# A change to a kernel

A Trainium2 kernel in Tile. Each change is traced through the code before it is run; then its result is given, and at the end why.

## The inputs

From the reference program:

~~~python
kernel_name = 'mk_adaln_ffn_d2_seqx_r4_0cfc04'
~~~

The reference program's inputs, by name, type and shape:

~~~text
x: float32 [128, 64, 512]
cond_2048: float32 [128, 512]
L0_cond_W_ih: float32 [512, 1536]
L0_cond_W_hh: float32 [512, 1536]
L0_cond_b_ih: float32 [1536]
L0_cond_b_hh: float32 [1536]
L0_ffn_weight: float32 [512, 512]
L0_ffn_bias: float32 [512]
L1_cond_b: float32 [512]
L1_ffn_gate_w: float32 [64, 512]
L1_ffn_w_gate: float32 [64, 512, 352]
L1_ffn_w_up: float32 [64, 512, 352]
L1_ffn_w_down: float32 [64, 352, 512]
L1_ffn_sw_gate: float32 [512, 704]
L1_ffn_sw_up: float32 [512, 704]
L1_ffn_sw_down: float32 [704, 512]
~~~

## The kernel

This version passes the check below.

~~~python
from contextlib import ExitStack
import concourse.bass as bass
import concourse.tile as tile
from concourse import mybir
from concourse.masks import make_identity
from concourse._compat import with_exitstack
F32 = mybir.dt.float32
BF16 = mybir.dt.bfloat16
I32 = mybir.dt.int32
F32R = mybir.dt.float32r
AF = mybir.ActivationFunctionType
ALU = mybir.AluOpType
AX = mybir.AxisListType
PSUM = bass.MemoryType.PSUM
DRAM = bass.MemoryType.DRAM
P = 128
B = 128
T = 64
D = 512
KD = D // P
NE = 64
TOPK = 6
CAP = 64
EI = 352
SI = 704
NT = B * T
NPAD = 64
TW = D + NE
DS = 32
NSL = D // 2 // DS
EPS = 1e-10
def expert_chunks():
    return [(c * P, min(P, EI - c * P)) for c in range((EI + P - 1) // P)]
@with_exitstack
def adaln_ffn_kernel(
    ctx: ExitStack,
    tc: tile.TileContext,
    x: bass.AP,
    xT: bass.AP,
    cond: bass.AP,
    taps: bass.AP,
    w_ih: bass.AP,
    w_hh: bass.AP,
    b_ih: bass.AP,
    b_hh: bass.AP,
    wfT: bass.AP,
    fbias: bass.AP,
    cbias: bass.AP,
    gateT: bass.AP,
    w_gate: bass.AP,
    w_up: bass.AP,
    w_down: bass.AP,
    sw_gate: bass.AP,
    sw_up: bass.AP,
    sw_down: bass.AP,
    out: bass.AP,
):
    nc = tc.nc
    dram = ctx.enter_context(tc.tile_pool(name="dram", bufs=1, space=DRAM))
    x1c = dram.tile([2 * NSL, T, B, DS], F32, name="x1c")
    tab = dram.tile([NT + NPAD, TW], F32, name="tab")
    tzd = dram.tile([2 * NSL, T, DS, T], F32, name="tzd")
    const = ctx.enter_context(tc.tile_pool(name="const", bufs=1))
    ident = const.tile([P, P], F32, name="ident")
    make_identity(nc, ident)
    cum = const.tile([P, T, NE], BF16, name="cum")
    cb = const.tile([P, D], F32, name="cb")
    nc.sync.dma_start(out=cb, in_=cbias.partition_broadcast(P))
    def load_rows(dst, src):
        nc.sync.dma_start(out=dst, in_=src.rearrange("(k p) n -> p k n", p=P))
    conv = ExitStack()
    cv = conv.enter_context(tc.tile_pool(name="cv", bufs=1, side="right"))
    cvx = conv.enter_context(tc.tile_pool(name="cvx", bufs=2, side="right"))
    tzs = []
    for i in range(2):
        tz = cv.tile([P, 2, DS, T], F32, name=f"tz{i}")
        for hf in range(2):
            nc.gpsimd.memset(tz[hf * T : (hf + 1) * T, 1 - hf], 0.0)
        tzs.append(tz)
    tab_t = tab[0:NT, :].rearrange("(b t) w -> t b w", t=T)
    out_t = out[0:NT, :].rearrange("(b t) d -> t b d", t=T)
    def toeplitz(q):
        i = nc.sync.dma_start(
            out=tzd[q],
            in_=bass.AP(taps.tensor, taps.offset + q * DS * 2 * T, [[1, T], [2 * T, DS], [1, T]]),
        )
        tc.keep_in_program_order(i)
    def load_toeplitz(sl):
        for hf in range(2):
            nc.sync.dma_start(
                out=tzs[sl % 2][hf * T : (hf + 1) * T, hf], in_=tzd[hf * NSL + sl]
            )
    with (
        tc.tile_pool(name="w0", bufs=1) as w0,
        tc.tile_pool(name="io0", bufs=3) as io0,
        tc.tile_pool(name="gi", bufs=2) as gip,
        tc.tile_pool(name="el0", bufs=2) as el0,
        tc.tile_pool(name="ps_gh", bufs=1, space=PSUM) as ps_gh,
        tc.tile_pool(name="ps_gi", bufs=2, space=PSUM) as ps_gi,
        tc.tile_pool(name="ps_f", bufs=1, space=PSUM) as ps_f,
        tc.tile_pool(name="ps_t0", bufs=2, space=PSUM) as ps_t0,
    ):
        zrow = w0.tile([NPAD, TW], F32, name="zrow")
        nc.gpsimd.memset(zrow, 0.0)
        nc.sync.dma_start(out=tab[NT : NT + NPAD, :], in_=zrow)
        nc.sync.dma_start(out=out[NT : NT + NPAD, :], in_=zrow[:, :D])
        xts, xns = {}, {}
        def load_x(t):
            xt = io0.tile([P, KD, B], F32, name="xt")
            nc.gpsimd.dma_start(out=xt, in_=xT[t])
            xn = io0.tile([P, D], F32, name="xn")
            nc.gpsimd.dma_start(out=xn, in_=x[:, t, :])
            xts[t], xns[t] = xt, xn
        h = el0.tile([P, D], F32, name="h")
        nc.sync.dma_start(out=h, in_=cond)
        load_x(0)
        wih = w0.tile([P, KD, 3 * D], F32, name="wih")
        load_rows(wih, w_ih)
        whh = w0.tile([P, KD, 3 * D], F32, name="whh")
        load_rows(whh, w_hh)
        bi = w0.tile([P, 3 * D], F32, name="bi")
        nc.sync.dma_start(out=bi, in_=b_ih.partition_broadcast(P))
        bh = w0.tile([P, 3 * D], F32, name="bh")
        nc.sync.dma_start(out=bh, in_=b_hh.partition_broadcast(P))
        nc.vector.tensor_add(bi[:, : 2 * D], bi[:, : 2 * D], bh[:, : 2 * D])
        fb = w0.tile([P, D], F32, name="fb")
        nc.sync.dma_start(out=fb, in_=fbias.partition_broadcast(P))
        wf = cvx.tile([P, B, DS], F32, name="xc").rearrange("p b e -> p (b e)")
        wf = wf[:, : KD * D].rearrange("p (k o) -> p k o", k=KD)
        load_rows(wf, wfT)
        ones = w0.tile([P, P], F32, name="ones")
        nc.gpsimd.memset(ones, 1.0)
        wfl = wf.rearrange("p k o -> p (k o)")
        part = w0.tile([P, T], F32, name="part")
        nc.vector.tensor_reduce(
            part, wfl.rearrange("p (a c) -> p a c", a=T), AX.X, ALU.add, apply_absolute_value=True
        )
        total = w0.tile([P, 1], F32, name="total")
        nc.vector.tensor_reduce(total, part, AX.X, ALU.add)
        ps_s = ps_f.tile([P, D], F32, name="psf")
        nc.tensor.matmul(ps_s[:, 0:1], ones, total, start=True, stop=True)
        scale = w0.tile([P, 1], F32, name="scale")
        nc.vector.tensor_scalar(scale, ps_s[:, 0:1], 1.0 / (D * D), None, ALU.mult)
        half = w0.tile([P, 1], F32, name="half")
        nc.vector.tensor_scalar(half, scale, EPS, 0.5, ALU.add, ALU.mult)
        nhalf = w0.tile([P, 1], F32, name="nhalf")
        nc.vector.tensor_scalar(nhalf, half, -1.0, None, ALU.mult)
        sgn = w0.tile([P, KD, D], F32R, name="sgn")
        for k in range(KD):
            neg = el0.tile([P, D], F32, name="r")
            nc.vector.tensor_scalar(neg, wf[:, k, :], nhalf, None, ALU.is_lt)
            nc.vector.scalar_tensor_tensor(sgn[:, k, :], wf[:, k, :], half, neg, ALU.is_gt, ALU.subtract)
        def input_gates(t):
            xt = xts.pop(t)
            g = gip.tile([P, 3 * D], F32, name="gi")
            for c in range(3):
                cols = slice(c * D, (c + 1) * D)
                ps = ps_gi.tile([P, D], F32, name="psgi")
                for k in range(KD):
                    nc.tensor.matmul(
                        ps, xt[:, k, :], wih[:, k, cols], start=(k == 0), stop=(k == KD - 1)
                    )
                nc.vector.tensor_add(g[:, cols], ps, bi[:, cols])
            return g
        def transposed(src):
            ps = ps_t0.tile([P, KD, B], F32, name="pst0")
            for k in range(KD):
                nc.tensor.transpose(ps[:, k, :], src[:, k * P : (k + 1) * P], ident)
            hT = el0.tile([P, KD, B], F32, name="hT")
            nc.scalar.copy(hT, ps)
            return hT
        def parts(hT):
            hi = el0.tile([P, KD, B], F32R, name="hhi")
            nc.scalar.copy(hi, hT)
            lo = el0.tile([P, KD, B], F32R, name="hlo")
            nc.vector.tensor_sub(lo, hT, hi)
            return hi, lo
        def ffn(t, pieces):
            xn = xns.pop(t)
            nc.gpsimd.tensor_add(xn, xn, fb)
            ps = ps_f.tile([P, D], F32, name="psf")
            for i, piece in enumerate(pieces):
                for k in range(KD):
                    nc.tensor.matmul(
                        ps,
                        piece[:, k, :],
                        sgn[:, k, :],
                        start=(i == 0 and k == 0),
                        stop=(i == 1 and k == KD - 1),
                    )
            x1 = io0.tile([P, D], F32, name="x1")
            nc.vector.scalar_tensor_tensor(x1, ps, scale, xn, ALU.mult, ALU.add)
            nc.sync.dma_start(out=out_t[t], in_=x1)
            nc.sync.dma_start(
                out=x1c[:, T - 1 - t, :, :].rearrange("q b e -> b q e"),
                in_=x1.rearrange("b (q e) -> b q e", e=DS),
            )
        hT = transposed(h)
        gi = input_gates(0)
        for t in range(T):
            if t + 1 < T:
                load_x(t + 1)
            if 2 <= t < 2 * NSL + 2:
                toeplitz(t - 2)
            ps_g = []
            for c in (0, 2, 1):
                ps = ps_gh.tile([P, D], F32, name=f"psgh{c}")
                for k in range(KD):
                    nc.tensor.matmul(
                        ps,
                        hT[:, k, :],
                        whh[:, k, c * D : (c + 1) * D],
                        start=(k == 0),
                        stop=(k == KD - 1),
                    )
                ps_g.append(ps)
            ps_r, ps_n, ps_z = ps_g
            r = el0.tile([P, D], F32, name="r")
            nc.vector.tensor_add(r, ps_r, gi[:, :D])
            nc.scalar.activation(r, r, AF.Sigmoid)
            n = el0.tile([P, D], F32, name="n")
            nc.vector.tensor_add(n, ps_n, bh[:, 2 * D :])
            nc.vector.tensor_mul(n, n, r)
            nc.vector.tensor_add(n, n, gi[:, 2 * D :])
            nc.scalar.activation(n, n, AF.Tanh)
            z = el0.tile([P, D], F32, name="z")
            nc.vector.tensor_add(z, ps_z, gi[:, D : 2 * D])
            nc.scalar.activation(z, z, AF.Sigmoid)
            h_new = el0.tile([P, D], F32, name="h")
            nc.vector.tensor_sub(h_new, h, n)
            nc.vector.tensor_mul(h_new, h_new, z)
            nc.vector.tensor_add(h_new, h_new, n)
            if t > 0:
                ffn(t - 1, pieces)
            if t + 1 < T:
                gi = input_gates(t + 1)
            h = h_new
            hT = transposed(h)
            pieces = parts(hT)
        ffn(T - 1, pieces)
    TH = T // 2
    hidp = [ctx.enter_context(tc.tile_pool(name="hid1", bufs=1))]
    hids = [None, hidp[0].tile([P, TH, D], F32, name="hid1")]
    first = ExitStack()
    hids[0] = first.enter_context(tc.tile_pool(name="hid0", bufs=1)).tile(
        [P, TH, D], F32, name="hid0"
    )
    def hid(t):
        return hids[t // TH][:, t % TH, :]
    cb_h = cb.rearrange("p (h d) -> p h d", h=2)
    with tc.tile_pool(name="ps_c", bufs=4, space=PSUM) as ps_c:
        for sl in range(NSL):
            load_toeplitz(sl)
            tz = tzs[sl % 2]
            xc = cvx.tile([P, B, DS], F32, name="xc")
            for hf in range(2):
                nc.sync.dma_start(out=xc[hf * T : (hf + 1) * T], in_=x1c[hf * NSL + sl])
            for g in range(DS // 4):
                ps = ps_c.tile([P, 4, 2, T], F32, name="psc")
                for j in range(4):
                    nc.tensor.matmul(
                        ps[:, j],
                        xc[:, :, g * 4 + j],
                        tz[:, :, g * 4 + j, :],
                        start=True,
                        stop=True,
                    )
                d = slice(sl * DS + g * 4, sl * DS + g * 4 + 4)
                for th in range(2):
                    nc.vector.tensor_tensor(
                        hids[th].rearrange("p t (h d) -> p t h d", h=2)[:, :, :, d],
                        ps[:, :, :, th * TH : (th + 1) * TH].rearrange("p j h t -> p t h j"),
                        cb_h[:, :, d].unsqueeze(1).to_broadcast([P, TH, 2, 4]),
                        ALU.add,
                    )
    conv.close()
    w1 = ctx.enter_context(tc.tile_pool(name="w1", bufs=1, side="right", reuse_waits="tile"))
    sh = ctx.enter_context(tc.tile_pool(name="sh", bufs=2, side="right"))
    ps_gu = ctx.enter_context(tc.tile_pool(name="ps_gu", bufs=2, space=PSUM))
    ps_y = ctx.enter_context(tc.tile_pool(name="ps_y", bufs=1, space=PSUM))
    gw = w1.tile([P, KD, NE], F32, name="gw")
    load_rows(gw, gateT)
    full = SI // P
    rest = SI - full * P
    swg = w1.tile([P, KD, full * P], F32, name="swg")
    load_rows(swg, sw_gate[:, : full * P])
    swu = w1.tile([P, KD, full * P], F32, name="swu")
    load_rows(swu, sw_up[:, : full * P])
    swr = w1.tile([P, KD, 2, rest], F32, name="swr")
    load_rows(swr[:, :, 0, :], sw_gate[:, full * P :])
    load_rows(swr[:, :, 1, :], sw_up[:, full * P :])
    swd = w1.tile([P, full, D], F32, name="swd")
    load_rows(swd, sw_down[: full * P, :])
    swdr = w1.tile([P, D], F32, name="swdr")
    for j in range(2):
        nc.sync.dma_start(out=swdr[j * rest : (j + 1) * rest, :], in_=sw_down[full * P :, :])
    NB = 2
    NI = T // NB
    def shared(i):
        t0 = i * NB
        th = t0 // TH
        rows = hids[th][:, t0 % TH : t0 % TH + NB, :].rearrange("p j (k b) -> p k j b", k=KD)
        aT = sh.tile([P, full, NB * P], F32, name="aT")
        for c in range(full):
            gu = ps_gu.tile([P, 2, NB * P], F32, name="gu")
            for w, sw in enumerate((swg, swu)):
                for k in range(KD):
                    nc.tensor.matmul(
                        gu[:, w, :],
                        sw[:, k, c * P : (c + 1) * P],
                        rows[:, k],
                        start=(k == 0),
                        stop=(k == KD - 1),
                    )
            sg = sh.tile([P, NB * P], F32, name="sg")
            nc.scalar.activation(sg, gu[:, 0, :], AF.Silu)
            nc.vector.tensor_mul(aT[:, c, :], sg, gu[:, 1, :])
            yield
        gu = ps_gu.tile([P, 2, NB * P], F32, name="gu")
        for k in range(KD):
            nc.tensor.matmul(
                gu[:, 0, :],
                swr[:, k].rearrange("p w n -> p (w n)"),
                rows[:, k],
                start=(k == 0),
                stop=(k == KD - 1),
            )
        sg = sh.tile([P, NB * P], F32, name="sg")
        nc.scalar.activation(sg[rest:], gu[:rest, 0, :], AF.Silu)
        aTr = sh.tile([P, P], F32, name="aTr")
        for j in range(NB):
            cols = slice(j * P, (j + 1) * P)
            nc.vector.tensor_mul(
                aTr[j * rest : (j + 1) * rest], sg[rest:, cols], gu[rest:, 0, cols]
            )
        ys = [ps_y.tile([P, D], F32, name=f"y{j}") for j in range(NB)]
        for j in range(NB):
            for c in range(full):
                nc.tensor.matmul(
                    ys[j],
                    aT[:, c, j * P : (j + 1) * P],
                    swd[:, c, :],
                    start=(c == 0),
                    stop=False,
                )
            yield
        for j in range(NB):
            half_ = slice(j * rest, (j + 1) * rest)
            nc.tensor.matmul(ys[j], aTr[half_], swdr[half_], start=False, stop=True)
        for j in range(NB):
            nc.vector.tensor_copy(hid(t0 + j), ys[j])
        yield
    def add_shared(i):
        for t in range(i * NB, i * NB + NB):
            nc.gpsimd.dma_start(out=out_t[t], in_=hid(t), accum_op=ALU.add)
    with (
        tc.tile_pool(name="sm", bufs=3) as sm,
        tc.tile_pool(name="ps_t1", bufs=2, space=PSUM) as ps_t1,
        tc.tile_pool(name="ps_l", bufs=2, space=PSUM) as ps_l,
    ):
        def route(t):
            ps = ps_t1.tile([P, KD, P], F32, name="pst1")
            for k in range(KD):
                nc.tensor.transpose(ps[:, k, :], hid(t)[:, k * P : (k + 1) * P], ident)
            hT = hid(t).rearrange("p (k b) -> p k b", k=KD)
            nc.vector.tensor_copy(hT, ps)
            lg = ps_l.tile([P, NE], F32, name="lg")
            for k in range(KD):
                nc.tensor.matmul(lg, hT[:, k, :], gw[:, k, :], start=(k == 0), stop=(k == KD - 1))
            nmax = sm.tile([P, 1], F32, name="nmax")
            nc.vector.tensor_reduce(nmax, lg, AX.X, ALU.max, negate=True)
            sc = sm.tile([P, NE + 2], F32, name="sc")
            nc.gpsimd.memset(sc[:, NE:], -1.0)
            ssum = sm.tile([P, 1], F32, name="ssum")
            nc.scalar.activation(sc[:, :NE], lg, AF.Exp, bias=nmax, accum_out=ssum)
            nc.vector.reciprocal(ssum, ssum)
            nc.vector.tensor_scalar(sc[:, :NE], sc[:, :NE], ssum, None, ALU.mult)
            nc.sync.dma_start(out=tab_t[t, :, D:], in_=sc[:, :NE])
            top = sm.tile([P, 8], F32, name="top")
            nc.vector.max(top, sc[:, :NE])
            nc.vector.memset(top[:, TOPK:], -1.0)
            rep = sm.tile([P, NE + 2], F32, name="rep")
            nc.vector.match_replace(rep, top, sc, -5.0)
            if t % TH == 0:
                nc.vector.tensor_scalar(cum[:, t, :], rep[:, :NE], -5.0, None, ALU.is_equal)
            else:
                nc.vector.scalar_tensor_tensor(
                    cum[:, t, :], rep[:, :NE], -5.0, cum[:, t - 1, :], ALU.is_equal, ALU.add
                )
        def put_rows(i):
            for t in (i * NB, i * NB + 1, TH + i * NB, TH + i * NB + 1):
                nc.sync.dma_start(out=tab_t[t, :, :D], in_=hid(t))
        put_rows(0)
        for i in range(NI // 2):
            if i + 1 < NI // 2:
                put_rows(i + 1)
            for t in range(i * NB, i * NB + NB):
                route(t)
            pieces = shared(i)
            next(pieces)
            for t in range(TH + i * NB, TH + i * NB + NB):
                route(t)
                next(pieces)
            for _ in pieces:
                pass
            add_shared(i)
        nc.vector.tensor_tensor(
            cum[:, TH:, :],
            cum[:, TH:, :],
            cum[:, TH - 1, :].unsqueeze(1).to_broadcast([P, TH, NE]),
            ALU.add,
        )
    first.close()
    slots = ctx.enter_context(tc.tile_pool(name="slots", bufs=1, reuse_waits="tile"))
    wex = ctx.enter_context(tc.tile_pool(name="wex", bufs=3, reuse_waits="tile"))
    ech = expert_chunks()
    efull = EI // P
    n_last = EI - efull * P
    def load_expert(e):
        wg = wex.tile([P, KD, EI], F32, name="wg")
        load_rows(wg, w_gate[e])
        wu = wex.tile([P, KD, EI], F32, name="wu")
        load_rows(wu, w_up[e])
        wd = wex.tile([P, len(ech), D], F32, name="wd")
        load_rows(wd[:, :efull, :], w_down[e, : efull * P, :])
        nc.sync.dma_start(out=wd[:n_last, efull, :], in_=w_down[e, efull * P :, :])
        return wg, wu, wd
    weights = {e: load_expert(e) for e in range(3)}
    NPAIR = NE // 2
    QB = 7
    NB_ = (NPAIR + QB - 1) // QB
    W = T + 2
    idxp = slots.tile([P, NPAIR], I32, name="idxp")
    idxo = slots.tile([CAP, NPAIR], I32, name="idxo")
    with (
        tc.tile_pool(name="cnt", bufs=1, reuse_waits="tile") as cn,
        tc.tile_pool(name="oh", bufs=2, reuse_waits="tile") as ohp,
        tc.tile_pool(name="le", bufs=2, reuse_waits="tile") as lep,
        tc.tile_pool(name="ps_b", bufs=1, space=PSUM) as ps_bp,
        tc.tile_pool(name="ps_n", bufs=3, space=PSUM) as ps_n,
    ):
        before = cn.tile([P, P], BF16, name="before")
        nc.gpsimd.memset(before, 1.0)
        nc.gpsimd.affine_select(
            out=before,
            in_=before,
            compare_op=ALU.is_gt,
            fill=0.0,
            base=0,
            pattern=[[1, P]],
            channel_multiplier=-1,
        )
        ci = cn.tile([P, 1], I32, name="ci")
        nc.gpsimd.iota(ci, pattern=[[0, 1]], base=0, channel_multiplier=1)
        bf = cn.tile([P, 1], F32, name="bf")
        nc.vector.tensor_copy(bf, ci)
        cf = cn.tile([P, 1], F32, name="cf")
        nc.vector.tensor_copy(cf, bf)
        nc.vector.tensor_scalar(cf[CAP:], cf[CAP:], float(CAP), None, ALU.subtract)
        c2i = cn.tile([P, CAP], I32, name="c2i")
        nc.gpsimd.iota(c2i, pattern=[[2, CAP]], base=0, channel_multiplier=0)
        c2 = cn.tile([P, CAP], BF16, name="c2")
        nc.vector.tensor_copy(c2, c2i)
        ps_b = ps_bp.tile([P, NE], F32, name="psb")
        nc.tensor.matmul(ps_b, before, cum[:, T - 1, :], start=True, stop=True)
        carry = cn.tile([P, NE], BF16, name="carry")
        nc.vector.tensor_scalar(carry, ps_b, float(CAP + 1), None, ALU.min)
        nrow = cn.tile([P, NE], BF16, name="nrow")
        nc.vector.tensor_copy(nrow, cum[:, T - 1, :])
        shift = cn.tile([P, NE], F32, name="shift")
        nc.vector.scalar_tensor_tensor(shift, carry, -2.0, nrow, ALU.mult, ALU.subtract)
        shiftb = cn.tile([P, NE], BF16, name="shiftb")
        nc.vector.tensor_scalar(shiftb, shift, 1.0, None, ALU.add)
        pos = cn.tile([P, W, NE], BF16, name="pos")
        nc.vector.tensor_tensor(
            pos[:, :T, :], cum, carry.unsqueeze(1).to_broadcast([P, T, NE]), ALU.add
        )
        nc.vector.memset(pos[:, T, :], 0.0)
        nc.vector.tensor_scalar(pos[:, T, :], pos[:, T, :], bf, None, ALU.add)
        nc.vector.memset(pos[:, T + 1, :], 1.0)
        cnt = cn.tile([P, NPAIR], F32, name="cnt")
        row = cn.tile([P, NPAIR], F32, name="row")
        one = cn.tile([P, NPAIR], F32, name="one")
        for g in range(NB_):
            q0, nq = g * QB, min(QB, NPAIR - g * QB)
            ex_ = slice(2 * q0, 2 * (q0 + nq))
            ne = 2 * nq
            far = ohp.tile([P, 2 * QB, CAP], BF16, name="far")
            nc.vector.tensor_tensor(
                far[:, :ne],
                shiftb[:, ex_].unsqueeze(2).to_broadcast([P, ne, CAP]),
                c2.unsqueeze(1).to_broadcast([P, ne, CAP]),
                ALU.add,
            )
            inrow = ohp.tile([P, 2 * QB, CAP], BF16, name="inrow")
            nc.scalar.activation(far[:, :ne], far[:, :ne], AF.Abs)
            nc.vector.tensor_tensor(
                inrow[:, :ne],
                far[:, :ne],
                nrow[:, ex_].unsqueeze(2).to_broadcast([P, ne, CAP]),
                ALU.is_lt,
            )
            found = ps_n.tile([P, QB, W], F32, name="found")
            for q in range(nq):
                for j in range(2):
                    nc.tensor.matmul(
                        found[j * CAP : (j + 1) * CAP, q, :],
                        inrow[:, 2 * q + j, :],
                        pos[:, :, 2 * (q0 + q) + j],
                        start=True,
                        stop=True,
                    )
            le = lep.tile([P, QB, T], F32, name="le")
            nc.vector.tensor_scalar(le[:, :nq], found[:, :nq, :T], cf, None, ALU.is_le)
            nc.vector.tensor_reduce(cnt[:, q0 : q0 + nq], le[:, :nq], AX.X, ALU.add)
            nc.vector.tensor_copy(row[:, q0 : q0 + nq], found[:, :nq, T])
            nc.vector.tensor_copy(one[:, q0 : q0 + nq], found[:, :nq, T + 1])
        nc.vector.scalar_tensor_tensor(cnt, row, float(T), cnt, ALU.mult, ALU.add)
        past = cn.tile([P, 1], F32, name="past")
        nc.vector.tensor_scalar(past, cf, float(NT - T), None, ALU.add)
        nc.vector.tensor_scalar(one, one, 1.0, past, ALU.subtract, ALU.mult)
        nc.vector.tensor_sub(cnt, cnt, one)
        nc.vector.tensor_copy(idxp, cnt)
        nc.vector.tensor_copy(idxo, idxp[CAP:, :])
    gat = ctx.enter_context(tc.tile_pool(name="gat", bufs=3, reuse_waits="tile"))
    ex = ctx.enter_context(tc.tile_pool(name="ex", bufs=2, reuse_waits="tile"))
    ps_t2 = ctx.enter_context(tc.tile_pool(name="ps_t2", bufs=1, space=PSUM))
    ps_g2 = ctx.enter_context(tc.tile_pool(name="ps_g2", bufs=1, space=PSUM))
    ps_y2 = ctx.enter_context(tc.tile_pool(name="ps_y2", bufs=1, space=PSUM))
    def gather(q):
        rows = gat.tile([P, TW], F32, name="rows")
        nc.gpsimd.indirect_dma_start(
            out=rows,
            out_offset=None,
            in_=tab,
            in_offset=bass.IndirectOffsetOnAxis(ap=idxp[:, q : q + 1], axis=0),
        )
        return rows
    halves = [slice(j * CAP, (j + 1) * CAP) for j in range(2)]
    gathered = {0: gather(0), 1: gather(1)}
    def expert_pair(q):
        for e in (2 * q + 3, 2 * q + 4):
            if e < NE:
                weights[e] = load_expert(e)
        if q + 2 < NPAIR:
            gathered[q + 2] = gather(q + 2)
        rows = gathered.pop(q)
        ws = [weights.pop(2 * q + j) for j in range(2)]
        rw = ex.tile([P, 1], F32, name="rw")
        for j in range(2):
            nc.vector.tensor_copy(rw[halves[j]], rows[halves[j], D + 2 * q + j : D + 2 * q + j + 1])
        ps = ps_t2.tile([P, KD, P], F32, name="pst2")
        for k in range(KD):
            nc.tensor.transpose(ps[:, k, :], rows[:, k * P : (k + 1) * P], ident)
        xeT = ex.tile([P, KD, P], F32, name="xeT")
        nc.vector.tensor_copy(xeT, ps)
        yield
        pg = ps_g2.tile([P, EI], F32, name="pg")
        pu = ps_g2.tile([P, EI], F32, name="pu")
        for which, acc in ((0, pg), (1, pu)):
            for k in range(KD):
                for j in range(2):
                    nc.tensor.matmul(
                        acc[halves[j]],
                        xeT[:, k, halves[j]],
                        ws[j][which][:, k, :],
                        start=(k == 0),
                        stop=(k == KD - 1),
                    )
        a = ex.tile([P, EI], F32, name="a")
        nc.scalar.activation(a, pg, AF.Silu)
        nc.vector.scalar_tensor_tensor(a, a, rw, pu, ALU.mult, ALU.mult)
        yield
        ps = ps_t2.tile([P, KD, P], F32, name="pst2")
        for c, (i0, n) in enumerate(ech):
            nc.tensor.transpose(ps[:n, c, :], a[:, i0 : i0 + n], ident)
        aeT = ex.tile([P, len(ech), P], F32, name="aeT")
        nc.vector.tensor_copy(aeT[:, :efull, :], ps[:, :efull, :])
        nc.vector.tensor_copy(aeT[:n_last, efull, :], ps[:n_last, efull, :])
        yield
        py = ps_y2.tile([P, D], F32, name="py")
        for c, (i0, n) in enumerate(ech):
            for j in range(2):
                nc.tensor.matmul(
                    py[halves[j]],
                    aeT[:n, c, halves[j]],
                    ws[j][2][:n, c, :],
                    start=(c == 0),
                    stop=(c == len(ech) - 1),
                )
        ys = ex.tile([P, D], F32, name="ys")
        nc.scalar.copy(ys, py)
        for j in range(2):
            nc.gpsimd.indirect_dma_start(
                out=out,
                out_offset=bass.IndirectOffsetOnAxis(
                    ap=(idxp[:CAP] if j == 0 else idxo)[:, q : q + 1], axis=0
                ),
                in_=ys[halves[j]],
                in_offset=None,
                compute_op=ALU.add,
            )
        yield
    def experts():
        for q in range(NPAIR):
            yield from expert_pair(q)
    routed = experts()
    SPREAD = 13
    slot = due = 0
    for i in range(NI // 2, NI):
        n = i - NI // 2
        for _ in shared(i):
            slot += 1
            while due < 4 * NPAIR and due * 8 * SPREAD < slot * 4 * NPAIR:
                next(routed)
                due += 1
        if n == SPREAD - 1:
            for p in range(NI // 2, i + 1):
                add_shared(p)
        elif n >= SPREAD:
            add_shared(i)
def kernel(**inputs):
    import numpy as np
    import concourse.bacc as bacc
    from concourse.bass_utils import run_bass_kernel_spmd
    def arr(a):
        return np.ascontiguousarray(np.asarray(a))
    x = np.asarray(inputs["x"])
    cond = np.asarray(inputs["cond_2048"])
    taps = np.zeros((D, 2 * T), cond.dtype)
    taps[:, T - 1 : 2 * T - 1] = cond[: B - T - 1 : -1].T
    ins = {
        "x": arr(x),
        "xT": arr(x.transpose(1, 2, 0).reshape(T, KD, P, B).transpose(0, 2, 1, 3)),
        "cond": arr(cond),
        "taps": taps,
        "w_ih": arr(inputs["L0_cond_W_ih"]),
        "w_hh": arr(inputs["L0_cond_W_hh"]),
        "b_ih": arr(inputs["L0_cond_b_ih"]),
        "b_hh": arr(inputs["L0_cond_b_hh"]),
        "wfT": arr(np.asarray(inputs["L0_ffn_weight"]).T),
        "fbias": arr(inputs["L0_ffn_bias"]),
        "cbias": arr(inputs["L1_cond_b"]),
        "gateT": arr(np.asarray(inputs["L1_ffn_gate_w"]).T),
        "w_gate": arr(inputs["L1_ffn_w_gate"]),
        "w_up": arr(inputs["L1_ffn_w_up"]),
        "w_down": arr(inputs["L1_ffn_w_down"]),
        "sw_gate": arr(inputs["L1_ffn_sw_gate"]),
        "sw_up": arr(inputs["L1_ffn_sw_up"]),
        "sw_down": arr(inputs["L1_ffn_sw_down"]),
    }
    nc = bacc.Bacc("TRN2", target_bir_lowering=False, num_devices=1)
    arrays, args = {}, []
    for name, a in ins.items():
        arrays[f"in_{name}_dram"] = a
        args.append(
            nc.dram_tensor(
                f"in_{name}_dram", a.shape, mybir.dt.from_np(a.dtype), kind="ExternalInput"
            ).ap()
        )
    args.append(nc.dram_tensor("out_0_dram", (NT + NPAD, D), F32, kind="ExternalOutput").ap())
    with tile.TileContext(nc) as tc:
        adaln_ffn_kernel(tc, *args)
    r = run_bass_kernel_spmd(nc, [arrays], core_ids=[0])
    return r.results[0]["out_0_dram"][:NT].reshape(B, T, D)
~~~

## The check

Each version is built for the chip and then run in the instruction-level simulator with its race detector on. The run must end, and the outputs must be finite and agree with the reference within bounds. A version can fail by a data race, a semaphore race, a deadlock, NaN or inf, wrong values, a read of memory that it has not written, or a refusal by the build. The simulator fills memory that was never written with NaN and refuses most reads of bytes that still belong to an earlier tile. Tile gives a tile its slot at its first write; tiles of one tag take their slots in the order in which the code first writes them, while other ready work may be reordered; a deadlock over slots is found when the kernel is built. The race detector takes semaphore waits and drains, with what follows from them, as order. Queue order serves between TensorE's matmuls and transposes, except in the row-tile case below; on another engine it does not order a compute instruction's write after an earlier compute instruction's read, whatever the distance. It also counts as data races, when nothing orders them, two engines on one PSUM bank and 32-partition quadrant, reads included; two matmuls from different row tiles of one tiling mode into one bank and quadrant; and two Pool instructions in which different Q7 cores both read or both write the same 16 partitions, the cores being counted from each operand's start partition. A wait on an engine's compute instruction covers its earlier compute instructions. Most reads of SBUF or PSUM bytes last written under another tensor's name are refused, padding included.

## Change 1, to the kernel above

~~~diff
--- before.py
+++ after.py
@@ -63,20 +63,22 @@
     const = ctx.enter_context(tc.tile_pool(name="const", bufs=1))
     ident = const.tile([P, P], F32, name="ident")
     make_identity(nc, ident)
-    cum = const.tile([P, T, NE], BF16, name="cum")
     cb = const.tile([P, D], F32, name="cb")
     nc.sync.dma_start(out=cb, in_=cbias.partition_broadcast(P))
     def load_rows(dst, src):
         nc.sync.dma_start(out=dst, in_=src.rearrange("(k p) n -> p k n", p=P))
     conv = ExitStack()
-    cv = conv.enter_context(tc.tile_pool(name="cv", bufs=1, side="right"))
-    cvx = conv.enter_context(tc.tile_pool(name="cvx", bufs=2, side="right"))
-    tzs = []
-    for i in range(2):
+    tzs, xcs = [], []
+    def conv_buffers(i):
+        cv = conv.enter_context(
+            tc.tile_pool(name=f"cv{i}", bufs=1, side="right", reuse_waits="tile")
+        )
         tz = cv.tile([P, 2, DS, T], F32, name=f"tz{i}")
         for hf in range(2):
             nc.gpsimd.memset(tz[hf * T : (hf + 1) * T, 1 - hf], 0.0)
         tzs.append(tz)
+        xcs.append(cv.tile([P, B, DS], F32, name=f"xc{i}"))
+    conv_buffers(0)
     tab_t = tab[0:NT, :].rearrange("(b t) w -> t b w", t=T)
     out_t = out[0:NT, :].rearrange("(b t) d -> t b d", t=T)
     def toeplitz(q):
@@ -90,46 +92,82 @@
             nc.sync.dma_start(
                 out=tzs[sl % 2][hf * T : (hf + 1) * T, hf], in_=tzd[hf * NSL + sl]
             )
+    HK = KD // 2
+    HD = D // 2
     with (
+        tc.tile_pool(name="io0", bufs=3) as io0,
+        tc.tile_pool(name="xp", bufs=2) as xpp,
+        tc.tile_pool(name="gi", bufs=9) as gip,
+        tc.tile_pool(name="gt", bufs=2) as gtp,
+        tc.tile_pool(name="el0", bufs=2) as el0,
         tc.tile_pool(name="w0", bufs=1) as w0,
-        tc.tile_pool(name="io0", bufs=3) as io0,
-        tc.tile_pool(name="gi", bufs=2) as gip,
-        tc.tile_pool(name="el0", bufs=2) as el0,
         tc.tile_pool(name="ps_gh", bufs=1, space=PSUM) as ps_gh,
-        tc.tile_pool(name="ps_gi", bufs=2, space=PSUM) as ps_gi,
+        tc.tile_pool(name="ps_gi", bufs=1, space=PSUM) as ps_gi,
         tc.tile_pool(name="ps_f", bufs=1, space=PSUM) as ps_f,
-        tc.tile_pool(name="ps_t0", bufs=2, space=PSUM) as ps_t0,
     ):
+        xps, xns = {}, {}
+        def load_pair(t):
+            xp = xpp.tile([P, 2, KD, B], F32, name="xp")
+            nc.gpsimd.dma_start(out=xp, in_=xT[t : t + 2].rearrange("t p k b -> p t k b"))
+            xps[t] = xp
+        def load_x(t):
+            xn = io0.tile([P, D], F32, name="xn")
+            nc.gpsimd.dma_start(out=xn, in_=x[:, t, :])
+            xns[t] = xn
+        load_pair(0)
+        h = el0.tile([P, D], F32, name="h")
+        wih = [w0.tile([P, KD, D], F32, name=f"wih{c}") for c in range(3)]
+        whh = [w0.tile([P, KD, D], F32, name=f"whh{c}") for c in range(3)]
+        bi = w0.tile([P, 3 * D], F32, name="bi")
+        bhn = w0.tile([P, D], F32, name="bhn")
+        fb = w0.tile([P, D], F32, name="fb")
+        xc0 = xcs[0].rearrange("p b e -> p (b e)")
+        bir = xc0[:1, KD * D : (KD + 3) * D]
+        nc.sync.dma_start(out=bir, in_=b_ih.unsqueeze(0))
+        bhr = tzs[0].rearrange("p h c t -> p (h c t)")[:1, : 3 * D]
+        nc.sync.dma_start(out=bhr, in_=b_hh.unsqueeze(0))
+        cols = [slice(c * D, (c + 1) * D) for c in range(3)]
+        load_rows(wih[0], w_ih[:, cols[0]])
+        nc.sync.dma_start(out=h, in_=cond)
+        load_rows(wih[2], w_ih[:, cols[2]])
+        load_pair(2)
+        load_rows(wih[1], w_ih[:, cols[1]])
+        for c in (0, 2, 1):
+            load_rows(whh[c], w_hh[:, cols[c]])
+        nc.sync.dma_start(out=fb, in_=fbias.partition_broadcast(P))
+        nc.sync.dma_start(out=cb, in_=cbias.partition_broadcast(P))
         zrow = w0.tile([NPAD, TW], F32, name="zrow")
         nc.gpsimd.memset(zrow, 0.0)
         nc.sync.dma_start(out=tab[NT : NT + NPAD, :], in_=zrow)
         nc.sync.dma_start(out=out[NT : NT + NPAD, :], in_=zrow[:, :D])
-        xts, xns = {}, {}
-        def load_x(t):
-            xt = io0.tile([P, KD, B], F32, name="xt")
-            nc.gpsimd.dma_start(out=xt, in_=xT[t])
-            xn = io0.tile([P, D], F32, name="xn")
-            nc.gpsimd.dma_start(out=xn, in_=x[:, t, :])
-            xts[t], xns[t] = xt, xn
-        h = el0.tile([P, D], F32, name="h")
-        nc.sync.dma_start(out=h, in_=cond)
-        load_x(0)
-        wih = w0.tile([P, KD, 3 * D], F32, name="wih")
-        load_rows(wih, w_ih)
-        whh = w0.tile([P, KD, 3 * D], F32, name="whh")
-        load_rows(whh, w_hh)
-        bi = w0.tile([P, 3 * D], F32, name="bi")
-        nc.sync.dma_start(out=bi, in_=b_ih.partition_broadcast(P))
-        bh = w0.tile([P, 3 * D], F32, name="bh")
-        nc.sync.dma_start(out=bh, in_=b_hh.partition_broadcast(P))
-        nc.vector.tensor_add(bi[:, : 2 * D], bi[:, : 2 * D], bh[:, : 2 * D])
-        fb = w0.tile([P, D], F32, name="fb")
-        nc.sync.dma_start(out=fb, in_=fbias.partition_broadcast(P))
-        wf = cvx.tile([P, B, DS], F32, name="xc").rearrange("p b e -> p (b e)")
-        wf = wf[:, : KD * D].rearrange("p (k o) -> p k o", k=KD)
+        ones = w0.tile([P, P], F32, name="ones")
+        nc.vector.memset(ones, 1.0)
+        def spread(dst, rows):
+            ps = ps_f.tile([P, D], F32, name="psf")
+            for i, row in enumerate(rows):
+                nc.tensor.matmul(
+                    ps, ones[:1, :], row, start=(i == 0), stop=(i == len(rows) - 1)
+                )
+            nc.scalar.copy(dst, ps)
+        spread(bi[:, cols[0]], [bir[:, cols[0]], bhr[:, cols[0]]])
+        spread(bi[:, cols[2]], [bir[:, cols[2]]])
+        spread(bi[:, cols[1]], [bir[:, cols[1]], bhr[:, cols[1]]])
+        spread(bhn, [bhr[:, cols[2]]])
+        wsum = {}
+        for c in (0, 2, 1):
+            w = wih[c]
+            w11, w12 = w[:, :HK, :HD], w[:, :HK, HD:]
+            w21, w22 = w[:, HK:, :HD], w[:, HK:, HD:]
+            t1 = w0.tile([P, HK, HD], F32, name=f"t1{c}")
+            nc.vector.tensor_sub(t1, w12, w11)
+            t2 = w0.tile([P, HK, HD], F32, name=f"t2{c}")
+            nc.vector.tensor_sub(t2, w22, t1)
+            nc.vector.tensor_sub(w12, w22, w12)
+            t4 = w0.tile([P, HK, HD], F32, name=f"t4{c}")
+            nc.vector.tensor_sub(t4, w21, t2)
+            wsum[c] = {1: w11, 2: w21, 3: w22, 4: t4, 5: t1, 6: t2, 7: w12}
+        wf = xc0[:, : KD * D].rearrange("p (k o) -> p k o", k=KD)
         load_rows(wf, wfT)
-        ones = w0.tile([P, P], F32, name="ones")
-        nc.gpsimd.memset(ones, 1.0)
         wfl = wf.rearrange("p k o -> p (k o)")
         part = w0.tile([P, T], F32, name="part")
         nc.vector.tensor_reduce(
@@ -150,20 +188,83 @@
             neg = el0.tile([P, D], F32, name="r")
             nc.vector.tensor_scalar(neg, wf[:, k, :], nhalf, None, ALU.is_lt)
             nc.vector.scalar_tensor_tensor(sgn[:, k, :], wf[:, k, :], half, neg, ALU.is_gt, ALU.subtract)
-        def input_gates(t):
-            xt = xts.pop(t)
-            g = gip.tile([P, 3 * D], F32, name="gi")
-            for c in range(3):
-                cols = slice(c * D, (c + 1) * D)
-                ps = ps_gi.tile([P, D], F32, name="psgi")
-                for k in range(KD):
+        gis = {}
+        def pair_operands(t):
+            xp = xps.pop(t)
+            x11, x12 = xp[:, 0, :HK], xp[:, 0, HK:]
+            x21, x22 = xp[:, 1, :HK], xp[:, 1, HK:]
+            s = xpp.tile([P, 3, HK, B], F32, name="xs")
+            s1, s2, s4 = s[:, 0], s[:, 1], s[:, 2]
+            nc.gpsimd.tensor_add(s1, x21, x22)
+            nc.gpsimd.tensor_sub(s2, s1, x11)
+            nc.gpsimd.tensor_sub(x21, x11, x21)
+            nc.gpsimd.tensor_sub(s4, x12, s2)
+            return {1: x11, 2: x12, 3: s4, 4: x22, 5: s1, 6: s2, 7: x21}
+        class Chunk:
+            def __init__(self, t, c, ops):
+                self.c, self.ops, self.ws = c, ops, wsum[c]
+                self.g = [gip.tile([P, 2, HD], F32, name="gi") for _ in range(2)]
+                gis[t, c], gis[t + 1, c] = (g.rearrange("p h d -> p (h d)") for g in self.g)
+                self.ps = {}
+            def product(self, n):
+                name, first = {
+                    1: ("psx", True),
+                    2: ("psx", False),
+                    6: ("psy", True),
+                    7: ("psw", True),
+                    4: ("psw", False),
+                    5: ("psz", True),
+                    3: ("psz", False),
+                }[n]
+                if first:
+                    self.ps[name] = ps_gi.tile([P, HD], F32, name=name)
+                ps = self.ps[name]
+                for k in range(HK):
                     nc.tensor.matmul(
-                        ps, xt[:, k, :], wih[:, k, cols], start=(k == 0), stop=(k == KD - 1)
+                        ps,
+                        self.ops[n][:, k, :],
+                        self.ws[n][:, k, :],
+                        start=(first and k == 0),
+                        stop=(k == HK - 1),
+                        skip_group_check=not first,
                     )
-                nc.vector.tensor_add(g[:, cols], ps, bi[:, cols])
-            return g
+                g0, g1 = self.g
+                add = nc.vector.tensor_add
+                both = ps.unsqueeze(1).to_broadcast([P, 2, HD])
+                b = bi[:, cols[self.c]].rearrange("p (h d) -> p h d", h=2)
+                if n == 1:
+                    self.p1 = gtp.tile([P, 2, HD], F32, name="p1")
+                    add(self.p1, both, b)
+                elif n == 6:
+                    self.u2 = gtp.tile([P, 2, HD], F32, name="u2")
+                    add(self.u2, both, self.p1)
+                elif n == 7:
+                    self.u3 = gtp.tile([P, HD], F32, name="u3")
+                    add(self.u3, ps, self.u2[:, 1])
+                elif n == 5:
+                    add(g1[:, 1], ps, self.u3)
+                elif n == 2:
+                    add(g0[:, 0], ps, b[:, 0])
+                elif n == 4:
+                    add(g1[:, 0], ps, self.u2[:, 0])
+                elif n == 3:
+                    add(g0[:, 1], ps, self.u2[:, 1])
+        def input_gates():
+            prev = None
+            for t in range(0, T, 2):
+                ops = pair_operands(t)
+                for c in (0, 2, 1):
+                    cur = Chunk(t, c, ops)
+                    for n in (1, 6, 7, 3, 2, 4, 5):
+                        which = prev if n == 3 else cur
+                        if which:
+                            which.product(n)
+                            yield
+                    prev = cur
+            prev.product(3)
+            yield
         def transposed(src):
-            ps = ps_t0.tile([P, KD, B], F32, name="pst0")
+            ps = ps_f.tile([P, D], F32, name="psf").rearrange("p (k b) -> p k b", k=KD)
             for k in range(KD):
                 nc.tensor.transpose(ps[:, k, :], src[:, k * P : (k + 1) * P], ident)
             hT = el0.tile([P, KD, B], F32, name="hT")
@@ -195,11 +296,16 @@
                 out=x1c[:, T - 1 - t, :, :].rearrange("q b e -> b q e"),
                 in_=x1.rearrange("b (q e) -> b q e", e=DS),
             )
+        stream = input_gates()
+        load_x(0)
+        for _ in range(24):
+            next(stream)
         hT = transposed(h)
-        gi = input_gates(0)
         for t in range(T):
             if t + 1 < T:
                 load_x(t + 1)
+            if t % 2 == 0 and 4 <= t + 4 < T:
+                load_pair(t + 4)
             if 2 <= t < 2 * NSL + 2:
                 toeplitz(t - 2)
             ps_g = []
@@ -207,24 +313,20 @@
                 ps = ps_gh.tile([P, D], F32, name=f"psgh{c}")
                 for k in range(KD):
                     nc.tensor.matmul(
-                        ps,
-                        hT[:, k, :],
-                        whh[:, k, c * D : (c + 1) * D],
-                        start=(k == 0),
-                        stop=(k == KD - 1),
+                        ps, hT[:, k, :], whh[c][:, k, :], start=(k == 0), stop=(k == KD - 1)
                     )
                 ps_g.append(ps)
             ps_r, ps_n, ps_z = ps_g
             r = el0.tile([P, D], F32, name="r")
-            nc.vector.tensor_add(r, ps_r, gi[:, :D])
+            nc.vector.tensor_add(r, ps_r, gis.pop((t, 0)))
             nc.scalar.activation(r, r, AF.Sigmoid)
             n = el0.tile([P, D], F32, name="n")
-            nc.vector.tensor_add(n, ps_n, bh[:, 2 * D :])
+            nc.vector.tensor_add(n, ps_n, bhn)
             nc.vector.tensor_mul(n, n, r)
-            nc.vector.tensor_add(n, n, gi[:, 2 * D :])
+            nc.vector.tensor_add(n, n, gis.pop((t, 2)))
             nc.scalar.activation(n, n, AF.Tanh)
             z = el0.tile([P, D], F32, name="z")
-            nc.vector.tensor_add(z, ps_z, gi[:, D : 2 * D])
+            nc.vector.tensor_add(z, ps_z, gis.pop((t, 1)))
             nc.scalar.activation(z, z, AF.Sigmoid)
             h_new = el0.tile([P, D], F32, name="h")
             nc.vector.tensor_sub(h_new, h, n)
@@ -232,13 +334,14 @@
             nc.vector.tensor_add(h_new, h_new, n)
             if t > 0:
                 ffn(t - 1, pieces)
-            if t + 1 < T:
-                gi = input_gates(t + 1)
+            for _ in range(11 - t % 2):
+                next(stream, None)
             h = h_new
             hT = transposed(h)
             pieces = parts(hT)
         ffn(T - 1, pieces)
     TH = T // 2
+    cum = ctx.enter_context(tc.tile_pool(name="cum", bufs=1)).tile([P, T, NE], BF16, name="cum")
     hidp = [ctx.enter_context(tc.tile_pool(name="hid1", bufs=1))]
     hids = [None, hidp[0].tile([P, TH, D], F32, name="hid1")]
     first = ExitStack()
@@ -247,12 +350,13 @@
     )
     def hid(t):
         return hids[t // TH][:, t % TH, :]
+    conv_buffers(1)
     cb_h = cb.rearrange("p (h d) -> p h d", h=2)
     with tc.tile_pool(name="ps_c", bufs=4, space=PSUM) as ps_c:
         for sl in range(NSL):
             load_toeplitz(sl)
             tz = tzs[sl % 2]
-            xc = cvx.tile([P, B, DS], F32, name="xc")
+            xc = xcs[sl % 2]
             for hf in range(2):
                 nc.sync.dma_start(out=xc[hf * T : (hf + 1) * T], in_=x1c[hf * NSL + sl])
             for g in range(DS // 4):
~~~

### Trace

1. Hunks in order.
 - `cum` leaves `const`. `cv`/`cvx` become `conv_buffers(i)`, with tiles `tz{i}` and `xc{i}` on the right side; only i=0 is opened early.
 - Pool list: `w0` goes last; `xp` and `gt` are new; `gi` has 9 slots; `ps_gi` has bufs=1; `ps_t0` is gone.
 - Weights are split per gate into `wih{c}` and `whh{c}`. Bias rows are staged in `xc0` and `tz0` and spread by K=1 matmuls. The `t1`, `t2`, `t4` tiles are new.
 - `input_gates` becomes a generator of seven products per gate and pair of steps.
 - `transposed` uses tag `psf`.
 - The step loop pops `gis`, loads pairs and advances the stream. `cum` and `conv_buffers(1)` come after the block. `xc` is indexed by `sl % 2`.

2. Space in phase one, in bytes per partition.
 - const 512+2048=2560; io0 (xn, x1) 12288; xp 2·4096+2·3072=14336; gi 9·2048=18432; gt 2·(2048+2048+1024)=10240; el0 seven tags, 28672.
 - w0: wih and whh 49152, bi 6144, bhn and fb 4096, zrow 2304, ones 512, part 256, nine t tiles 18432, sgn 8192, four small 128, giving 89216.
 - The left side is 175744. The right side is tz0 16384 + xc0 16384 = 32768. The total is 208512.
 - The Trainium skill leaves about 208 KiB (212992) after the descriptor scratch, so it fits. The earlier layout added the same way gives 210560, which is larger.
 - Conv phase: 2560+8192+131072+65536=207360. It fits.

3. PSUM: psgh0/2/1 take 3 banks; psx, psy, psw, psz take 4; psf takes 1. That is exactly 8.

4. Are the staged bias rows disturbed? `bir` is partition 0 of `xc0`, elements 2048..3583; `wf` covers 0..2047, so they are disjoint. `bhr` is partition 0 of `tz0`, elements 0..1535, all in h=0. For partitions 0–63 the memset writes `1 - hf` = 1, elements 2048 and up. The toeplitz load later overwrites `tz[0:64, 0]` whole, so no bias is left in it. `xc0` is filled by its two half loads. Every read is under the name that wrote it.

5. Is the bias arithmetic kept? `spread` uses `ones[:1, :]` against a one-partition row, both starting at partition 0, so one row tile. Gates 0 and 1 sum both biases; gate 2 has b_ih only, and `bhn` gets b_hh's third part. This equals the old `bi` and `bh`. `ones` is memset before use. The second load of `cb` rewrites equal data.

6. Is the seven-product scheme right? Let A be two time rows and B the weight quadrants.
 - t1=B12−B11, t2=B22−t1, w12 becomes B22−B12 after t1 has read it, t4=B21−t2.
 - s1=A21+A22, s2=s1−A11, x21 becomes A11−A21 after s1 has read it, s4=A12−s2.
 - u2=P1+P6+b. g0[0]=P1+P2+b0. g1[1]=P5+u3 with u3=P7+u2[1]. g1[0]=P7+P4+u2[0], where P4 carries the negated t4, matching U3−P4. g0[1]=P5+P3+u2[1].
 - This is Winograd's form with the bias once in each quadrant. The bias half index agrees: u2[1] holds b1, used for right-half outputs; u2[0] holds b0.

7. Accumulation across reads. psx takes product 1 with start, then product 2 without; psw takes 7 then 4; psz takes 5 then 3. The bits stay set, since each tile owns a bank and no other start falls in between; the Trainium skill says a matmul without `first_mm` adds where the bit is set, and that a synchronised mid-group read is allowed. Product 7 is read by u3 before product 4 adds: the same tile, so a tracked dependence. `skip_group_check=not first` covers the reopened groups. Each add has one PSUM input.

8. Stream counts. The first chunk yields 6, later ones 7, and one is left at the end: 6+95·7+1=672. The initial 24 cover pair 0 (20), then pair 1 chunk 0's products 1, 6, 7, with pair 0's last product 3 at number 24. All gates of t=0 and 1 are ready. Each two steps advance 11+10=21, so before step 2m the count is 24+21m, which finishes pair m. At the end 24+672 exceeds 672; `next(stream, None)` absorbs it.

9. Is a pair loaded before use? Pair m+2 begins at number 42+21m, in step 2m+1 (numbers 36+21m to 45+21m). `load_pair(t + 4)` ran at step 2m. The last load is t=58 for 62. Its slot belonged to pair m, whose last product was number 24+21m, already written. `xs` alternates likewise.

10. Could nine `gi` slots deadlock? If the slots rotated strictly, tile 6(m+1)+j would follow tile 6m−3+j. j=0..2 would need pair m−1, finished. j=3 would need pair m's g0 of gate 0, read in step 2m before the advance. j=4 is written at number 39+21m, in step 2m+1, and would need g1 of gate 0, read earlier in that step. j=5 would need g0 of gate 2, read in step 2m. In program order at most 7 are live. First writes also go in order: product 2 writes g0, then 4 writes g1.

11. The other single or double slots. psz: the previous chunk's 3 precedes the current 5. u2: bufs=2, the previous one is read at its 3, before the next chunk's 6. psf: each `ffn` and `transposed` tile is drained before the next is written in code, and neither drain needs a later psf. No cycle appears.

12. Pool operations. Operands all start at partition 0, so each core keeps its own 16 partitions; none is in PSUM. The overwrite of x21 follows s2, which waits on s1, and that wait covers s1's earlier read of x21.

13. Pool stacks. Left: cum, hid1, hid0; `first.close()` removes the top. Right: cv0, cv1; `conv.close()` unwinds in reverse. cv1 spans about 147,000..180,000, over the tail of `w0`; its tiles wait for those tiles' releases through `reuse_waits="tile"`, and `w0` users need nothing from cv1. tz1 gets its zero blocks from the memset before load_toeplitz(1). `xc` is now one tile per parity, so the reload two slices later is an ordinary write-after-read on that tile. `cum` is first written in `route(0)`, and t=TH starts with tensor_scalar as before.

14. Remaining doubt: rounding. Winograd sums in fp32 cost a few more ulps in the gates, and a near-tied route could flip; the gates are bounded and the growth is small.

15. No fault was found. The riskiest new access is the reuse of `gi` slots; nine slots for at most 7 live tiles close it. The forecast is a pass, with small doubt over rounding and tight space.

Verdict before the run: it passes the check (chance of passing: 86 in 100).

### Result

The version passed the check. It also gave the right result on a Trainium2 chip.

## Why change 1 passed

A near version read memory that it had not written, or went out of bounds:

~~~text
RuntimeError: Attempt to read data for sbuf tensor gi_260 (id: 55) accessed memory that's partially uninitialized
~~~

From that version to this one:

~~~diff
--- before.py
+++ after.py
@@ -299,5 +299,5 @@
         stream = input_gates()
         load_x(0)
-        for _ in range(21):
+        for _ in range(24):
             next(stream)
         hT = transposed(h)
~~~

The tightest place is the point where a step reads the gates of its pair. `for n in (1, 6, 7, 3, 2, 4, 5)` runs `which = prev if n == 3 else cur`, so a chunk's product 3, the only writer of `g0[:, 1]`, comes as the fourth product of the next chunk. Pair 0 has 20 products of its own turn; its gate-1 product 3 is number 24. Later pairs finish at 24+21m, except the last, which has no next chunk and finishes at 672.

`for _ in range(24)` plus `range(11 - t % 2)`, which is 11+10=21 per two steps, gives a count of 24+21m before step 2m. Every pair m but the last is just complete, with no product to spare.

With 21, the stream stops after pair 1's first product. In step 0 `nc.vector.tensor_add(z, ps_z, gis.pop((t, 1)))` comes before that step's advance and reads a `gi` tile whose right half is unwritten. That fits the message: a `gi` tile that is "partially uninitialized". The message does not name the reading instruction, but by the counts only the `z` adds of even steps read a `gi` half too early, and this is the first of them. The rule, that unwritten SBUF may as a rule not be read, comes from the check and the message; the counts come from the code.

The trace in hindsight. The forecast was right, and step 8 decided it: "pair 0's last product 3 at number 24", with 24+21m before step 2m, recounts correctly, as do the 672 products and the byte sums of step 2.

Step 11 is false: "the previous one is read at its 3, before the next chunk's 6". The order is 1, 6, 7, 3, so the previous `u2` is read after the next chunk's 6. Two `u2` tiles are live together, and `gtp` with `bufs=2` holds both; the conclusion stands.

Step 12 is too broad: "Operands all start at partition 0" is false of `nc.gpsimd.memset(tz[hf * T : (hf + 1) * T, 1 - hf], 0.0)`, which starts at partition 64 for `hf` = 1. It holds for the adds and subtractions of `pair_operands`, and the memset was there before the change.

Step 15 ranked the `gi` slot reuse as riskiest, while the near version failed at the zero-slack read of step 8. The pass settles step 14's rounding doubt for the inputs run, and step 2's space.

To carry over. When a generator runs ahead of its consumer and defers one product into the next chunk, count the yields up to that deferred write and compare them with the priming count plus the advances before the first read and a middle read.
